# A change to a kernel

A Trainium2 kernel in raw Bass. Each change is traced through the code before it is run; then its result is given, and at the end why.

## The inputs

From the reference program:

~~~python
kernel_name = 'mk_gnn_preln_d1_gnn_r8_1a4c0d'
_drawn_inputs = setup_inputs
def setup_inputs(seed: int=0):
    np.random.seed(seed)
    _w = jnp.asarray
    def _rec_inputs():
        import jax
        import jax.numpy as jnp
        _gk = jax.random.key(seed)
        x = -0.0005121 + 1.001 * jax.random.normal(jax.random.fold_in(_gk, 1), (6250, 64), jnp.float32)
        _s = jax.random.randint(jax.random.fold_in(_gk, 2), (100000,), 0, 6250, jnp.int32)
        _d = jax.random.randint(jax.random.fold_in(_gk, 3), (100000,), 0, 6250, jnp.int32)
        _loop = jnp.arange(6250, dtype=jnp.int32)
        src = jnp.concatenate([_s, _d, _loop])
        dst = jnp.concatenate([_d, _s, _loop])
        _o = jnp.argsort(dst, stable=True)
        src = src[_o]
        dst = dst[_o]
        edge_attr_64 = -8.16379e-05 + 0.999858 * jax.random.normal(jax.random.fold_in(_gk, 12), (206250, 64), jnp.float32)
        return (x, src, dst, edge_attr_64)
    x, src, dst, edge_attr_64 = _rec_inputs()
    def _L0_gnn_setup():
        import jax, jax.numpy as jnp
        import numpy as np
        N_NODES = 6250
        N_EDGES = 200000
        HID = 64
        key = jax.random.key(seed)
        ks = jax.random.split(key, 8)
        node_feat = jax.random.normal(ks[0], (N_NODES, HID), dtype=jnp.float32)
        edge_feat = jax.random.normal(ks[1], (N_EDGES, HID), dtype=jnp.float32)
        src = jax.random.randint(ks[2], (N_EDGES,), 0, N_NODES, dtype=jnp.int32)
        dst = jax.random.randint(ks[3], (N_EDGES,), 0, N_NODES, dtype=jnp.int32)
        s1 = 1.0 / np.sqrt(HID)
        s2 = 1.0 / np.sqrt(2 * HID)
        W1 = jax.random.uniform(ks[4], (HID, 2 * HID), jnp.float32, -s1, s1)
        b1 = jax.random.uniform(ks[5], (2 * HID,), jnp.float32, -s1, s1)
        W2 = jax.random.uniform(ks[6], (2 * HID, HID), jnp.float32, -s2, s2)
        b2 = jax.random.uniform(ks[7], (HID,), jnp.float32, -s2, s2)
        return {'node_feat': node_feat, 'edge_feat': edge_feat, 'src': src, 'dst': dst, 'W1': W1, 'b1': b1, 'W2': W2, 'b2': b2}
    _L0_gnn_all = _L0_gnn_setup()
    _L0_gnn_in = {k: v for k, v in _L0_gnn_all.items() if k in ('W1', 'b1', 'W2', 'b2')}
    del _L0_gnn_all
    return {'x': x, 'src': src, 'dst': dst, 'edge_attr_64': edge_attr_64, 'L0_gnn_W1': _L0_gnn_in['W1'], 'L0_gnn_b1': _L0_gnn_in['b1'], 'L0_gnn_W2': _L0_gnn_in['W2'], 'L0_gnn_b2': _L0_gnn_in['b2']}
def setup_inputs(seed=0):
    import zlib
    import numpy as np
    out = dict(_drawn_inputs(seed))
    spreads = {}
    factors = {'L0_gnn_b1': 7.07, 'L0_gnn_b2': 3.761}
    for name, (base, spread) in spreads.items():
        noise = np.random.default_rng([zlib.crc32(name.encode()), seed]).standard_normal(out[name].shape)
        drawn = base * np.exp(spread * noise) if base else spread * noise
        out[name] = jnp.asarray(drawn.astype(out[name].dtype))
    for name, factor in factors.items():
        out[name] = (out[name] * factor).astype(out[name].dtype)
    return out
~~~

## The kernel

This version passes the check below. Parts that the changes do not touch are left out, as marked.

~~~python
import numpy as np
import concourse.bass as bass
from concourse import mybir
from contextlib import ExitStack
def build_gnn_layer(nc, x, src, dst, edge, w1, b1, w2, b2, out):
    f32, i32, bf16 = mybir.dt.float32, mybir.dt.int32, mybir.dt.bfloat16
    ALU = mybir.AluOpType
    ACT = mybir.ActivationFunctionType
    AX = mybir.AxisListType
    P = 128
    N, F = x.shape
    E = dst.shape[0]
    HID = w1.shape[1]
    EPS = 1e-5
    NT = -(-N // P)
    NLAST = N - (NT - 1) * P
    SLOTS = 64
    LAST = NT // 2
    DTS = LAST + 1
    HALF = 56
    assert NT % 2 == 1 and 2 * HALF >= NLAST and HALF % 8 == 0
    ROWP, STEP = 125, 66
# ... lines 23 to 25 left out
    assert ROWS * STEP == E
    ROWS_16, LAST_16 = 112, 96
    CK, KK, W = 18, 2, 24
    CHUNK = P * KK
# ... lines 30 to 50 stand in the diff
        if not first <= turn <= last:
            return range(0)
        n, t = last - first + 1, turn - first
        return range(number * t // n, number * (t + 1) // n)
    h_dram = nc.dram_tensor("h_rows", (P * NT, F), f32, kind="Internal").ap()
    comb_dram = nc.dram_tensor("comb_rows", (E + SLOTS, 2), i32, kind="Internal").ap()
    ctx = ExitStack()
    with ctx:
        def sb(name, shape, dt=f32):
            return ctx.enter_context(nc.sbuf_tensor(name, shape, dt))
        def ps(name, shape, dt=f32):
            return ctx.enter_context(nc.psum_tensor(name, shape, dt))
        def sem(name):
            return ctx.enter_context(nc.semaphore(name))
        x_sb = sb("x_sb", [P, NT, F])
        h_sb = sb("h_sb", [P, NT, F])
        h_parts = sb("h_parts", [P, NT, 3, F], bf16)
        counts = [sb(f"counts{b}", [P, NT, 2 * P], bf16) for b in range(2)]
        arena = [counts[b][:, :, :].rearrange("p s q -> p (s q)") for b in range(2)]
        edges = [sb(f"edges{b}", [P, CK, KK * F]) for b in range(SLOT_EDGES)]
        e_hot = [sb(f"e_hot{b}", [P, TILES_E, W]) for b in range(2)]
        lo_hot = [sb(f"lo_hot{b}", [P, BATCH, P], bf16) for b in range(2)]
        hi_hot = [sb(f"hi_hot{b}", [P, BATCH, HI], bf16) for b in range(2)]
        dst_sb = sb("dst_sb", [ROWP, PER + 1], i32)
        comb_sb = arena[0][0:ROWP, 0:4 * PER]
        src_sb = lo_hot[1][:, :, :].rearrange("p i w -> p (i w)")[0:ROWP, 0:2 * PER].bitcast(i32)
        a_eq = arena[0][0:ROWP, 4 * PER:4 * PER + PR * HI]
        assert 4 * PER + PR * HI <= NT * 2 * P and 2 * PER <= BATCH * P
        sq_sb = arena[1][:, 0:2 * NT * F].bitcast(f32).rearrange("p (t f) -> p t f", f=F)
        l_hot = arena[1][0:ROWP, 2 * NT * F:2 * NT * F + PR * P]
        a_lt = arena[1][0:ROWP, 2 * NT * F + PR * P:2 * NT * F + PR * (P + HI)]
        assert 2 * NT * F + PR * (P + HI) <= NT * 2 * P
        hi_i = edges[2][:, :, :].rearrange("p c e -> p (c e)")[0:ROWP, 0:PER].bitcast(i32)
        lo_i = edges[3][:, :, :].rearrange("p c e -> p (c e)")[0:ROWP, 0:PER].bitcast(i32)
        agg = arena[0].bitcast(f32)
# ... lines 86 to 97 left out
        rp_f = sb("rp_f", [P, NT + 1])
# ... lines 99 to 104 left out
        hi_m = [sb(f"hi_m{b}", [P, 2 * SLOTS], bf16) for b in range(2)]
# ... lines 106 to 110 left out
        tile_base = sb("tile_base", [2 * CK, 1])
        rel_sb = [sb(f"rel_sb{b}", [P, 2, CK, KK]) for b in range(2)]
        pad_sb = sb("pad_sb", [SLOTS, 2])
        low_row = sb("low_row", [P, 2, CK])
        win_tab = sb("win_tab", [P, 2, CK, W])
# ... lines 116 to 123 left out
        ident = wide[:, P - 1:2 * P - 1]
        next_a, next_b = wide[:, P:2 * P], wide[:, 0:P]
        ident_b = sb("ident_b", [P, P], bf16)
# ... lines 127 to 131 left out
        w1_sb = sb("w1_sb", [2 * F, HID])
        w2_sb = sb("w2_sb", [HID, F])
        b1_col = sb("b1_col", [HID, 1])
        b2_all = sb("b2_all", [P, F])
        agg_sb = sb("agg_sb", [P, 2 * P])
        hid_sb = sb("hid_sb", [P, 2 * P])
        o_sb = [sb(f"o_sb{b}", [P, 2, F]) for b in range(2)]
        far_w = sb("far_w", [P, 6])
        far_t = sb("far_t", [P, 6])
        far_d = sb("far_d", [P, 3, NT])
        far_c = sb("far_c", [P, 2, 2, CK])
        worst = sb("worst", [P, 1])
        flag_f = sb("flag_f", [1, 1])
        flag_i = sb("flag_i", [1, 1], i32)
        g_dst = sb("g_dst", [P, 1], i32)
        g_src = sb("g_src", [P, 1], i32)
        g_rel = sb("g_rel", [P, 1])
# ... lines 149 to 167 stand in the diff
        src_in = sem("src_in")
        x_zero = sem("x_zero")
        x_in = [sem(f"x_in{s}") for s in range(SLICES)]
        const_made, pool_step, dve_step = sem("const_made"), sem("pool_step"), sem("dve_step")
        split_made, comb_made, comb_out = sem("split_made"), sem("comb_made"), sem("comb_out")
        first_made, rows_found, rows_made_idx = sem("first_made"), sem("rows_found"), sem("rows_made_idx")
        mean_sub, squared, var_made, std_made = sem("mean_sub"), sem("squared"), sem("var_made"), sem("std_made")
        h_made, h_out, part_made, rest_made = sem("h_made"), sem("h_out"), sem("part_made"), sem("rest_made")
        rest_in_parts = sem("rest_in_parts")
        bias_added = sem("bias_added")
        rows_in = [sem("rows_in0"), sem("rows_in1")]
        below_made, cnt_made, rp_made = sem("below_made"), sem("cnt_made"), sem("rp_made")
        shifted, shift_made = sem("shifted"), sem("shift_made")
        idx_made, r0_set, r0_made = sem("idx_made"), sem("r0_set"), sem("r0_made")
        ell_in = [sem("ell_in0"), sem("ell_in1")]
        matched, turned, codes_made = sem("matched"), sem("turned"), sem("codes_made")
        hots_made, counted, copied = sem("hots_made"), sem("counted"), sem("copied")
        dst_rows_in = [sem("dst_rows_in0"), sem("dst_rows_in1")]
        rel_made, rel_turned, rel_copied, e_hots = sem("rel_made"), sem("rel_turned"), sem("rel_copied"), sem("e_hots")
        edges_in = [sem(f"edges_in{b}") for b in range(SLOT_EDGES)]
        edges_done, sums_done = sem("edges_done"), sem("sums_done")
# ... lines 189 to 196 stand in the diff
            def x_slice_dmas(s):
                return (CUTS[s] < NT - 1) + 2 * (CUTS[s + 1] == NT)
            row_groups = [slice(0, ROWS_16), slice(ROWS_16, ROWP)]
# ... lines 200 to 203 left out
            def _(sp):
                for rows in row_groups:
                    sp.dma_start(dst_sb[rows, 0:PER], edge_rows(dst)[rows, :]).then_inc(dst_in, 16)
                for rows in row_groups:
                    sp.dma_start(src_sb[rows, :], edge_rows(src)[rows, :]).then_inc(src_in, 16)
                for s in range(SLICES):
# ... lines 210 to 213 left out
                    if hi == NT:
                        sp.wait_ge(x_zero, 1)
                        for rows in last_groups:
                            sp.dma_start(x_sb[rows, NT - 1, :], x[(NT - 1) * P:N, :][rows, :]).then_inc(x_in[s], 16)
                def load_edges(t, first):
                    if t >= SLOT_EDGES:
                        sp.wait_ge(edges_done, t - SLOT_EDGES + 1)
                    for c in range(0, CK, CK // 2):
                        sp.dma_start(edges[t % SLOT_EDGES][:, c:c + CK // 2, :],
                                     edge[bass.ds(first + c * CHUNK, RANGE // 2), :].rearrange(
                                         "(c p k) f -> p c (k f)", p=P, k=KK)).then_inc(edges_in[t % SLOT_EDGES], 16)
                def load_dst_rows(j, h, first):
                    sp.dma_start(dst_rows[j % 2][h * CK:(h + 1) * CK, :],
                                 dst[bass.ds(first, RANGE)].rearrange("(c e) -> c e", e=CHUNK)
                                 ).then_inc(dst_rows_in[j % 2], 16)
                def store_rows(f):
                    sp.wait_ge(rows_added, f + 1)
                    if f < LAST:
                        sp.dma_start(out[2 * f * P:(2 * f + 2) * P, :].rearrange("(h p) f -> p h f", p=P),
                                     o_sb[f % 2][:, :, :]).then_inc(rows_out[f % 2], 16)
# ... lines 234 to 237 left out
                def load_weights():
                    sp.dma_start(w1_sb[0:F, :], w1[:, :]).then_inc(w_in, 16)
                    sp.dma_start(w1_sb[F:2 * F, :], w1[:, :]).then_inc(w_in, 16)
                    sp.dma_start(w2_sb[:, :], w2[:, :]).then_inc(w_in, 16)
                    sp.dma_start(b1_col[:, :], b1[:].rearrange("(p o) -> p o", o=1)).then_inc(w_in, 16)
                    sp.dma_start(b2_all[:, :], b2[:].rearrange("(o f) -> o f", o=1).to_broadcast([P, F])).then_inc(w_in, 16)
# ... lines 244 to 270 left out
                store_rows(DTS - 2)
                store_rows(DTS - 1)
                sp.wait_ge(h_out, 16)
                sp.wait_ge(rows_out[0], 16 * (LAST // 2 + 2))
                sp.wait_ge(rows_out[1], 16 * ((LAST + 1) // 2))
            @block.scalar
            def _(act):
# ... lines 278 to 286 left out
                for rows in row_groups:
                    act.dma_start(comb_dram[0:E, :].rearrange("(p e) w -> p (e w)", p=ROWP)[rows, :],
                                  comb_sb[rows, :].bitcast(i32)).then_inc(comb_out, 16)
                for s in range(SLICES):
                    at = slice(CUTS[s], CUTS[s + 1])
                    act.wait_ge(mean_sub, s + 1)
                    nc.scalar.activation(sq_sb[:, at, :], h_sb[:, at, :], ACT.Square).then_inc(squared, 1)
                def root():
                    act.wait_ge(var_made, SLICES)
                    nc.scalar.activation(std[:, :], var[:, :], ACT.Sqrt, bias=eps_col[:, 0:1],
                                         scale=1.0 / F).then_inc(std_made, 1)
# ... lines 298 to 301 left out
                    else:
                        act.wait_ge(rest_made, 1)
                        nc.scalar.copy(h_parts[:, :, 1, :], tops(rest_sb)).then_inc(part_made, 1)
# ... lines 305 to 313 stand in the diff
                    if j >= 2:
# ... lines 315 to 321 stand in the diff
                    if f >= 1:
                        act.wait_ge(hid_made, f)
                    cols = 2 * P if f < LAST else 2 * HALF
                    nc.scalar.copy(agg_sb[:, 0:cols], sum_ps[f % 2][:, 0:cols]).then_inc(agg_copied, 1)
                def relu(f):
                    act.wait_ge(hid_made, f + 1)
                    act.wait_ge(w_in, 80)
# ... lines 329 to 343 stand in the diff
                for j in range(DTS + 1):
                    f = j - 2
                    if f >= 0:
                        copy_agg(f)
                    if j == 0:
                        act.wait_ge(comb_out, 48)
                        act.wait_ge(rows_found, 1)
                    if j == 1:
# ... lines 352 to 364 stand in the diff
                relu(DTS - 1)
            @block.gpsimd
            def _(pool):
                steps = [0]
                def chain(instruction):
                    steps[0] += 1
                    instruction.then_inc(pool_step, 1)
                    pool.wait_ge(pool_step, steps[0])
# ... lines 373 to 376 left out
                chain(nc.gpsimd.memset(pad_sb[:, 1:2], FAR_NODE))
                nc.gpsimd.memset(rp_f[:, :], float(E))
# ... lines 379 to 381 left out
                chain(table(iota_hi[:, :], [[2, HI]], 0))
                pool.sem_inc(const_made, 1)
# ... lines 384 to 387 left out
                chain(table(node_f[:, :], [[P, NT + 1]], 0, 1))
                nc.gpsimd.tensor_scalar(node_f[:, NT:NT + 1], node_f[:, NT:NT + 1], float(HALF - P), None, ALU.add)
                chain(nc.gpsimd.affine_select(out=wide[:, :], in_=ones[:, :], compare_op=ALU.is_equal, fill=0.0,
                                              base=P - 1, pattern=[[-1, 2 * P]], channel_multiplier=1))
                chain(nc.gpsimd.tensor_copy(ident_b[:, :], ident))
                pool.sem_inc(const_made, 1)
                def edge_tables():
                    last_shift = float(NLAST - (31 * 4 + 16))
                    nc.gpsimd.tensor_scalar(tile_base[:, :], iota_p[0:2 * CK, :], float(CK), None, ALU.is_ge)
                    nc.gpsimd.tensor_scalar(low_row[:, 0, :], low_raw[:, 0:CK], 0.0, float(P - W), ALU.max, ALU.min)
                    chain(nc.gpsimd.tensor_scalar(low_row[:, 1, :], low_raw[:, 0:CK], last_shift, 0.0, ALU.add, ALU.max))
                    nc.gpsimd.tensor_scalar(tile_base[:, :], tile_base[:, :], float(P), None, ALU.mult)
                    chain(nc.gpsimd.tensor_scalar(low_row[:, 1, :], low_row[:, 1, :], float(P - W), None, ALU.min))
                    for v in range(2):
                        last = nc.gpsimd.tensor_tensor(
# ... lines 403 to 406 left out
                    pool.sem_inc(const_made, 1)
# ... lines 408 to 422 left out
                def gather_slots(j):
                    pool.wait_ge(idx_made, j + 1)
                    if j == LAST:
                        pool.wait_ge(shift_made, 1)
                    if j >= 2:
                        pool.wait_ge(turned, j - 1)
                    for h in range(2):
                        rows = HALF if j == LAST and h == 1 else P
# ... lines 431 to 435 left out
                def make_rel(j):
# ... lines 437 to 440 left out
                    nc.gpsimd.tensor_scalar(rel_rows[j % 2][0:n * CK, :], dst_rows[j % 2][0:n * CK, :],
                                            float(2 * j * P), tile_base[0:n * CK, 0:1],
                                            ALU.subtract, ALU.subtract).then_inc(rel_made, 1)
# ... lines 444 to 472 left out
            def _(dve):
                steps = [0]
                def chain(instruction):
                    steps[0] += 1
                    instruction.then_inc(dve_step, 1)
                    dve.wait_ge(dve_step, steps[0])
# ... lines 479 to 481 left out
                def subtract_mean(s):
                    at = slice(CUTS[s], CUTS[s + 1])
# ... lines 484 to 486 left out
                    nc.vector.tensor_tensor(h_sb[:, at, :], x_sb[:, at, :], per_node(mean, s),
                                            ALU.subtract).then_inc(mean_sub, 1)
                def variance(s):
                    at = slice(CUTS[s], CUTS[s + 1])
                    dve.wait_ge(squared, s + 1)
                    nc.vector.tensor_reduce(var[:, at], sq_sb[:, at, :], AX.X, ALU.add).then_inc(var_made, 1)
# ... lines 493 to 499 left out
                def find_rows():
# ... lines 501 to 504 left out
                    for values, source in ((first_af, first_a), (first_bf, first_b)):
                        last = nc.vector.tensor_copy(values[:, :, :],
# ... lines 507 to 522 left out
                def take_rows():
# ... lines 524 to 527 left out
                    chain(nc.vector.tensor_scalar(row_base[:, :], row_base[:, :], float(STEP), None, ALU.mult))
                def find_below(j):
                    n = tiles_in(j)
                    dve.wait_ge(rows_in[j % 2], 32 * (j // 2) + 16 * n)
                    nodes = node_f[:, 2 * j:2 * j + n].rearrange("p (h o) -> p h o", o=1)
                    nc.vector.tensor_tensor(below[j % 2][:, 0:n, :], g2[j % 2][:, 0:n, :],
                                            bc(nodes, [P, n, STEP]), ALU.is_lt).then_inc(below_made, 1)
                def count_below(j):
                    n = tiles_in(j)
# ... lines 537 to 539 left out
                def rest_of_h():
                    dve.wait_ge(h_made, SLICES)
                    nc.vector.tensor_tensor(rest_sb, h_sb[:, :, :], tops(h_sb), ALU.subtract).then_inc(rest_made, 1)
                def rest_of_rest():
                    dve.wait_ge(rest_made, 1)
                    nc.vector.tensor_tensor(h_parts[:, :, 2, :], rest_sb, tops(rest_sb), ALU.subtract
                                            ).then_inc(rest_in_parts, 1)
                def set_pointers(j):
                    n = tiles_in(j)
# ... lines 549 to 551 left out
                    nc.vector.tensor_tensor(rp_f[:, 2 * j:2 * j + n], cnt[j % 2][:, 0:n], row_base[:, 2 * j:2 * j + n],
                                            ALU.add).then_inc(rp_made, 1)
                def match(j):
                    dve.wait_ge(ell_in[j % 2], 32 * (j // 2 + 1))
                    if j >= 2:
                        dve.wait_ge(turned, j - 1)
                    words = ell[j % 2][:, :, :, :].rearrange("p h s w -> p (h s w)")
                    nodes, his = words.bitcast(f32)[:, 1::2], words.bitcast(bf16)[:, 1::4]
                    for h in range(2):
                        at = slice(h * SLOTS, (h + 1) * SLOTS)
                        col = 2 * j + h
                        last = nc.vector.scalar_tensor_tensor(out=hi_m[j % 2][:, at], in0=nodes[:, at],
                                                              scalar=node_f[:, col:col + 1], in1=his[:, at],
# ... lines 565 to 576 stand in the diff
                            bc(table_ap.rearrange("p (o a t) -> p o a t", o=1, t=2), [P, pairs, width // 2, 2]),
                            bc(codes[j % 2][:, which, first:first + pairs, :].rearrange("p i (o t) -> p i o t", o=1),
                               [P, pairs, width // 2, 2]), ALU.is_equal)
                    one(lo_hot[n % 2][:, 0:pairs, :], iota_lo[:, :], 0, P)
                    one(hi_hot[n % 2][:, 0:pairs, :], iota_hi[:, :], 1, HI).then_inc(hots_made, 1)
                def edge_hots(m, h):
                    dve.wait_ge(rel_copied, m + 1)
# ... lines 584 to 586 left out
                    nc.vector.tensor_tensor(
                        e_hot[h][:, :, :].rearrange("p (c k) w -> p c k w", k=KK),
                        bc(win_tab[:, m // LAST, :, :].rearrange("p c (o w) -> p c o w", o=1), [P, CK, KK, W]),
                        bc(rel_sb[m % 2][:, h, :, :].rearrange("p c (k o) -> p c k o", o=1), [P, CK, KK, W]),
                        ALU.is_equal).then_inc(e_hots, 1)
                def add_rows(f):
                    n = tiles_in(f)
                    dve.wait_ge(rows_made, f + 1)
                    dve.wait_ge(bias_added, f + 1)
# ... lines 596 to 602 stand in the diff
                    nc.vector.memset(far_t[:, 5:6], 0.0)
                    for v in range(2):
                        nc.vector.tensor_scalar(far_c[:, v, 0, :], low_row[:, v, :], float(W - 1), iota_p[:, 0:1],
                                                ALU.add, ALU.is_lt)
                        last = nc.vector.tensor_scalar(far_c[:, v, 1, :], low_row[:, v, :], iota_p[:, 0:1], None, ALU.is_le)
                    chain(last)
                    chain(nc.vector.tensor_reduce(far_t[:, 1:5], far_c[:, :, :, :], AX.X, ALU.add))
                    nc.vector.tensor_scalar(far_t[:, 1:5:2], far_t[:, 1:5:2], -float(CHUNK), None, ALU.mult)
# ... lines 611 to 623 stand in the diff
                    chain(nc.vector.tensor_copy(far_w[:, 3:5], far_d[:, 1:3, NT - 1]))
                    chain(nc.vector.tensor_tensor(far_w[:, :], far_w[:, :], far_t[:, :], ALU.subtract))
                    nc.vector.tensor_reduce(worst[:, :], far_w[:, :], AX.X, ALU.max).then_inc(worst_made, 1)
                def make_flag():
                    dve.wait_ge(worst_turned, 1)
                    chain(nc.vector.tensor_reduce(flag_f[:, :], worst_ps[0:1, :], AX.X, ALU.max))
                    chain(nc.vector.tensor_scalar(flag_f[:, :], flag_f[:, :], 0.0, 1.0, ALU.max, ALU.min))
                    nc.vector.tensor_copy(flag_i[:, :], flag_f[:, :]).then_inc(flag_made, 1)
# ... lines 632 to 648 left out
                for j in range(DTS):
                    for b in range(batches_of(j)):
                        hots(j, b)
                        if j == 0 and b == 0:
                            rest_of_h()
                        if j == 0 and b == 2:
                            rest_of_rest()
                        if b == 0 and j >= 1:
# ... lines 657 to 667 stand in the diff
                            count_below(j + 2)
                        if b == (2 if j + 2 < LAST else 1) and j + 2 < DTS:
                            set_pointers(j + 2)
                edge_hots(DTS - 1, 0)
                limits()
                how_far()
                add_rows(DTS - 2)
                make_flag()
                add_rows(DTS - 1)
            @block.tensor
            def _(pe):
                pe.wait_ge(first_made, 1)
                for k in range(PR):
                    nc.tensor.matmul(row_ps, l_hot[:, k * P:(k + 1) * P], a_eq[:, k * HI:k * HI + NT],
                                     start=(k == 0), stop=False, skip_group_check=True)
                for k in range(PR):
                    last = nc.tensor.matmul(row_ps, ones_b[0:ROWP, :], a_lt[:, k * HI:k * HI + NT],
                                            start=False, stop=(k == PR - 1), skip_group_check=True)
                last.then_inc(rows_found, 1)
                pe.wait_ge(const_made, 2)
                def turn_codes(j):
# ... lines 689 to 722 stand in the diff
                    return 2 * P if m < LAST else 2 * HALF
                parts = h_parts[:, :, :, :].rearrange("p s a f -> p s (a f)")
                def high_sums(m, his):
                    cols = sum_cols(m)
                    for s in his:
                        nc.tensor.matmul(sum_ps[m % 2][:, 0:cols], parts[:, s, 0:2 * F],
                                         counts[m % 2][:, s, 0:cols], start=(s == 0), stop=False,
                                         skip_group_check=True)
                def low_sums(m, his):
                    cols = sum_cols(m)
                    for s in his:
                        half = slice(s % 2 * F, s % 2 * F + F)
                        last = nc.tensor.matmul(sum_ps[m % 2][half, 0:cols], parts[:, s, 2 * F:3 * F],
                                                counts[m % 2][:, s, 0:cols], start=False, stop=False,
                                                skip_group_check=True)
                    return last
                def edge_sums(m, h, tiles):
                    t = 2 * m + h
                    for i in tiles:
                        c, k = i // KK, i % KK
                        if i == 0:
                            pe.wait_ge(edges_in[t % SLOT_EDGES], 32 * (t // SLOT_EDGES + 1))
                            pe.wait_ge(e_hots, t + 1)
                        low = h * P + lows[m // LAST][c]
                        half = slice(k * F, (k + 1) * F)
                        last = nc.tensor.matmul(sum_ps[m % 2][half, low:low + W],
                                                edges[t % SLOT_EDGES][:, c, k * F:(k + 1) * F], e_hot[h][:, i, :],
                                                start=False, stop=False, skip_group_check=True)
                        if i == TILES_E - 1:
                            last.then_inc(edges_done, 1)
                raw = [31 * (c // 4) + 8 * (c % 4) - 8 for c in range(CK)]
                lows = [[min(max(r, 0), P - W) for r in raw],
                        [min(max(r + NLAST - (31 * 4 + 16), 0), P - W) for r in raw]]
                def hidden(f):
                    cols = 2 * P if f < LAST else 2 * HALF
# ... lines 758 to 777 stand in the diff
                            if f == 0:
                                pe.wait_ge(w_in, 80)
                            hidden(f)
                        if f >= 0 and v == 1:
                            rows(f)
# ... lines 783 to 819 stand in the diff
                              skip_runtime_bounds_check_because="made as 0 or 1")
        g_cleared, g_in, g_gath, g_hots, g_sums, g_adds, g_cols, g_turn = [
            sem(s) for s in ("g_cleared", "g_in", "g_gathered", "g_hot_made", "g_summed", "g_added", "g_col_made", "g_turn")]
        g_hid, g_relu, g_rows, g_out_made, g_out = [
            sem(s) for s in ("g_hid_made", "g_relu_made", "g_rows_made", "g_out_made", "g_out")]
# ... lines 825 to 830 left out
        with nc.If(anew):
            with nc.Block() as block:
# ... lines 833 to 850 left out
                def _(pool):
                    def gather(n):
                        pool.wait_ge(g_in, n * 48 + 48)
                        pool.sem_inc(g_turn, 1)
# ... lines 855 to 861 left out
                def _(dve):
# ... lines 863 to 865 left out
                    def windows(n):
                        with dve.Fori(0, NT) as w:
# ... lines 868 to 873 left out
                            part = agg[0:F, bass.ds(w * P, P)]
                            nc.vector.tensor_tensor(part, part, sum_ps[0][0:F, 0:P], ALU.add).then_inc(g_adds, 1)
# ... lines 876 to 878 left out
                    nc.vector.memset(agg[0:F, :], 0.0).then_inc(g_adds, 1)
# ... lines 880 to 890 left out
                def _(pe):
                    def tile(n):
                        with pe.Fori(0, NT) as w:
                            pe.wait_ge(g_gath, n * 16 + 16)
                            pe.wait_ge(g_hots, n * NT + w + 1)
                            nc.tensor.matmul(sum_ps[0][0:F, 0:P], g_msg[:, 0, :], g_hot[:, :], start=True, stop=False)
                            nc.tensor.matmul(sum_ps[0][0:F, 0:P], g_msg[:, 1, :], g_hot[:, :],
# ... lines 898 to 901 left out
            with nc.Block() as block:
                @block.tensor
                def _(pe):
                    for t in range(NT):
# ... lines 906 to 922 stand in the diff
                    for t in range(NT):
                        n = rows_in_tile(t)
# ... lines 925 to 931 stand in the diff
                    for t in range(NT):
                        n = rows_in_tile(t)
                        sp.wait_ge(g_out_made, t + 1)
                        sp.dma_start(out[t * P:t * P + n, :], o_sb[0][0:n, 0, :]).then_inc(g_out, 16)
# ... lines 936 to 949 left out
~~~

## The check

Each version is built for the chip and then run in the instruction-level simulator with its race detector on. The run must end, and the outputs must be finite and agree with the reference within bounds. A version can fail by a data race, a semaphore race, a deadlock, NaN or inf, wrong values, a read of memory that it has not written, or a refusal by the build. The simulator fills memory that was never written with NaN and refuses most reads of bytes that still belong to an earlier tile.

## Change 1, to the kernel above

~~~diff
--- before.py
+++ after.py
@@ -30,21 +30,31 @@
     RANGE = CK * CHUNK
     SLOT_EDGES = 4
     TILES_E = CK * KK
-    BATCH = 32
+    BATCH = 26
+    ROUNDS, STEPS = 5, 15
     HI = 50
     FAR_NODE = -1.0
+    BATCHES = [[26, 26, 26, 25, 25], [19, 19, 18]]
+    assert sum(BATCHES[0]) == P and sum(BATCHES[1]) == HALF and max(BATCHES[0]) == BATCH
+    def batches_of(j):
+        return len(BATCHES[j // LAST])
+    def batch_pairs(j, b):
+        return BATCHES[j // LAST][b]
+    def batch_first(j, b):
+        return sum(BATCHES[j // LAST][:b])
+    def batch_index(j, b):
+        return ROUNDS * j + b
     def steps_of(j):
-        return 16 if j < LAST else HALF // 8
+        return 3 * batches_of(j)
     def step_index(j, u):
-        return 16 * j + u
-    def batches_of(j):
-        return 4 if j < LAST else 2
-    def batch_pairs(j, b):
-        return BATCH if j < LAST or b == 0 else HALF - BATCH
-    def batch_end(n):
-        if n < 4 * LAST:
-            return 4 * n + 3
-        return 16 * LAST + (3 if n == 4 * LAST else HALF // 8 - 1)
+        return STEPS * j + u
+    def step_pairs(j, u):
+        pairs = batch_pairs(j, u // 3)
+        cuts = [-(-pairs * k // 3) for k in range(4)]
+        return cuts[u % 3], cuts[u % 3 + 1]
+    def counted_after(n):
+        j = min(n // ROUNDS, LAST)
+        return step_index(j, 3 * (n - ROUNDS * j) + 2) + 1
     def tiles_in(j):
         return 2 if j < LAST else 1
     def share(number, first, last, turn):
@@ -149,19 +159,21 @@
         g_far = sb("g_far", [P, 1])
         g_hot = sb("g_hot", [P, P])
         g_msg = sb("g_msg", [P, 2, F])
-        count_ps = [ps(f"count_ps{b}", [P, 2, 512]) for b in range(2)]
+        count_ps = [ps(f"count_ps{b}", [P, 2, 512]) for b in range(3)]
         sum_ps = [ps(f"sum_ps{b}", [P, 512]) for b in range(2)]
-        head_ps = ps("head_ps", [P, 512])
-        hid_ps = head_ps[:, 0:2 * P]
-        out_ps = head_ps[:, 2 * P:2 * P + 2 * F]
-        turn_ps = ps("turn_ps", [P, 512])
-        codes_ps = turn_ps[:, 0:P].bitcast(bf16)
-        rel_ps = turn_ps[:, P:P + KK * 2 * CK]
-        row_ps = turn_ps[:, 208:208 + NT]
-        shift_ps = turn_ps[:, 260:261]
-        next_ps = turn_ps[:, 264:264 + NT]
-        base_ps = turn_ps[:, 320:320 + NT]
-        worst_ps = turn_ps[:, 376:376 + P]
+        def hid_ps(f):
+            return sum_ps[f % 2][:, 0:2 * P]
+        def out_ps(f):
+            return sum_ps[f % 2][:, 2 * P:2 * P + 2 * F]
+        def codes_ps(j):
+            return sum_ps[(j + 1) % 2][:, 3 * P:4 * P].bitcast(bf16)
+        def rel_ps(j):
+            return sum_ps[j % 2][:, 0:KK * 2 * CK]
+        row_ps = sum_ps[0][:, 0:NT]
+        shift_ps = sum_ps[LAST % 2][:, 260:261]
+        next_ps = sum_ps[LAST % 2][:, 264:264 + NT]
+        base_ps = sum_ps[LAST % 2][:, 320:320 + NT]
+        worst_ps = sum_ps[(LAST + 1) % 2][:, 3 * P:4 * P]
         SLICES = 4
         CUTS = [NT * s // SLICES for s in range(SLICES + 1)]
         dst_in, next_in, w_in = sem("dst_in"), sem("next_in"), sem("w_in")
@@ -189,8 +201,8 @@
         agg_copied, hid_made, relu_made = sem("agg_copied"), sem("hid_made"), sem("relu_made")
         rows_made, rows_added = sem("rows_made"), sem("rows_added")
         rows_out = [sem("rows_out0"), sem("rows_out1")]
-        far_found, worst_made, worst_turned, flag_made = (
-            sem("far_found"), sem("worst_made"), sem("worst_turned"), sem("flag_made"))
+        far_found, far_read, worst_made, worst_turned, flag_made = (
+            sem("far_found"), sem("far_read"), sem("worst_made"), sem("worst_turned"), sem("flag_made"))
         def bc(ap, shape):
             return ap.to_broadcast(shape)
         with nc.Block() as block:
@@ -305,9 +317,9 @@
                 def take_codes(j):
                     act.wait_ge(turned, j + 1)
                     if j >= 2:
-                        act.wait_ge(hots_made, 4 * (j - 1))
+                        act.wait_ge(hots_made, batch_index(j - 1, 0))
                     nc.scalar.copy(codes[j % 2][:, :, :, :],
-                                   bc(codes_ps.rearrange("p (c i o) -> p c i o", c=2, o=1), [P, 2, P, 2])
+                                   bc(codes_ps(j).rearrange("p (c i o) -> p c i o", c=2, o=1), [P, 2, P, 2])
                                    ).then_inc(codes_made, 1)
                 def take_rel(j):
                     act.wait_ge(rel_turned, j + 1)
@@ -315,7 +327,7 @@
                         act.wait_ge(e_hots, 2 * (j - 1))
                     used = tiles_in(j) * CK
                     nc.scalar.copy(rel_sb[j % 2][:, :, :, :].rearrange("p h c k -> p k (h c)")[:, :, 0:used],
-                                   rel_ps.rearrange("p (k r) -> p k r", k=KK)[:, :, 0:used]).then_inc(rel_copied, 1)
+                                   rel_ps(j).rearrange("p (k r) -> p k r", k=KK)[:, :, 0:used]).then_inc(rel_copied, 1)
                 def copy_agg(f):
                     act.wait_ge(sums_done, f + 1)
                     act.wait_ge(edges_done, min(2 * f + 2, NT))
@@ -329,15 +341,17 @@
                     if f >= 1:
                         act.wait_ge(rows_made, f)
                     cols = 2 * P if f < LAST else 2 * HALF
-                    nc.scalar.activation(hid_sb[:, 0:cols], hid_ps[:, 0:cols], ACT.Relu,
+                    nc.scalar.activation(hid_sb[:, 0:cols], hid_ps(f)[:, 0:cols], ACT.Relu,
                                          bias=b1_col[:, 0:1]).then_inc(relu_made, 1)
                 def copy_counts(j, u):
                     g = step_index(j, u)
                     act.wait_ge(counted, g + 1)
                     half = P if j < LAST else HALF
+                    a, b = step_pairs(j, u)
+                    first = batch_first(j, u // 3)
                     nc.scalar.copy(
-                        counts[j % 2][:, :, 0:2 * half].rearrange("p s (h i) -> p h s i", h=2)[:, :, :, 8 * u:8 * u + 8],
-                        count_ps[g % 2][:, :, 0:8 * NT].rearrange("p h (i s) -> p h s i", s=NT)).then_inc(copied, 1)
+                        counts[j % 2][:, :, 0:2 * half].rearrange("p s (h i) -> p h s i", h=2)[:, :, :, first + a:first + b],
+                        count_ps[u % 3][:, :, 0:(b - a) * NT].rearrange("p h (i s) -> p h s i", s=NT)).then_inc(copied, 1)
                 root()
                 take_codes(0)
                 take_part(0)
@@ -352,13 +366,13 @@
                         act.wait_ge(rest_in_parts, 1)
                     for u in range(steps_of(j) if j < DTS else 0):
                         copy_counts(j, u)
-                        if u == 1 and f >= 0:
+                        if u == 2 and f >= 0:
                             relu(f)
-                        if j == 0 and u == 7:
+                        if j == 0 and u == 8:
                             take_part(1)
-                        if u == min(7, steps_of(j) - 1):
+                        if u == 8:
                             take_rel(j)
-                        if u == 9 and j + 1 < DTS:
+                        if u == 8 and j + 1 < DTS:
                             take_codes(j + 1)
                 relu(DTS - 2)
                 copy_agg(DTS - 1)
@@ -565,12 +579,12 @@
                                                               op0=ALU.not_equal, op1=ALU.add)
                     last.then_inc(matched, 1)
                 def hots(j, b):
-                    n = 4 * j + b
+                    n = batch_index(j, b)
                     pairs = batch_pairs(j, b)
-                    first = b * BATCH
+                    first = batch_first(j, b)
                     dve.wait_ge(codes_made, j + 1)
                     if n >= 2:
-                        dve.wait_ge(counted, batch_end(n - 2) + 1)
+                        dve.wait_ge(counted, counted_after(n - 2))
                     def one(out_ap, table_ap, which, width):
                         return nc.vector.tensor_tensor(
                             out_ap.rearrange("p i (a t) -> p i a t", t=2),
@@ -596,7 +610,7 @@
                     if f >= 2:
                         dve.wait_ge(rows_out[f % 2], 16 * (f // 2))
                     nc.vector.tensor_tensor(o_sb[f % 2][:, 0:n, :],
-                                            out_ps[:, 0:n * F].rearrange("p (h f) -> p h f", f=F),
+                                            out_ps(f)[:, 0:n * F].rearrange("p (h f) -> p h f", f=F),
                                             x_sb[:, 2 * f:2 * f + n, :], ALU.add).then_inc(rows_added, 1)
                 def limits():
                     nc.vector.memset(far_t[:, 0:1], float(SLOTS))
@@ -611,13 +625,14 @@
                     chain(nc.vector.tensor_scalar(far_t[:, 2:5:2], far_t[:, 2:5:2], float(CHUNK), None, ALU.mult))
                 def how_far():
                     dve.wait_ge(far_found, 1)
+                    nc.vector.tensor_tensor(far_d[:, 0, :], next_ps, rp_f[:, 0:NT], ALU.subtract)
+                    chain(nc.vector.tensor_tensor(far_d[:, 1, :], base_ps, rp_f[:, 0:NT], ALU.subtract))
+                    dve.sem_inc(far_read, 1)
                     dve.wait_ge(h_out, 16)
                     dve.wait_ge(next_in, 32)
                     nc.vector.memset(far_w[:, :], 0.0)
                     chain(nc.vector.tensor_tensor(out_of_order, dst_sb[:, 0:PER], dst_sb[:, 1:PER + 1], ALU.is_gt))
                     nc.vector.tensor_reduce(far_w[0:ROWP, 5:6], out_of_order, AX.X, ALU.max)
-                    nc.vector.tensor_tensor(far_d[:, 0, :], next_ps, rp_f[:, 0:NT], ALU.subtract)
-                    chain(nc.vector.tensor_tensor(far_d[:, 1, :], base_ps, rp_f[:, 0:NT], ALU.subtract))
                     chain(nc.vector.tensor_tensor(far_d[:, 2, :], far_d[:, 0, :], far_d[:, 1, :], ALU.subtract))
                     nc.vector.tensor_reduce(far_w[:, 0:1], far_d[:, 0, :], AX.X, ALU.max)
                     nc.vector.tensor_reduce(far_w[:, 1:3], far_d[:, 1:3, 0:NT - 1], AX.X, ALU.max)
@@ -657,11 +672,11 @@
                             edge_hots(j - 1, 0)
                         if b == 1 and j >= 1:
                             edge_hots(j - 1, 1)
-                        if b == 1 and j + 1 < DTS:
+                        if b == 2 and j + 1 < DTS:
                             match(j + 1)
-                        if b == 1 and j >= 2:
+                        if b == min(3, batches_of(j) - 1) and j >= 2:
                             add_rows(j - 2)
-                        if b == 3 and j == LAST - 2:
+                        if b == 4 and j == LAST - 2:
                             dve.wait_ge(shifted, 1)
                             nc.vector.tensor_copy(ell_idx[LAST % 2][0:HALF, 1:2], shift_ps[0:HALF, :]).then_inc(shift_made, 1)
                         if b == (1 if j + 2 < LAST else 0) and j + 2 < DTS:
@@ -689,34 +704,35 @@
                     pe.wait_ge(matched, j + 1)
                     if j >= 1:
                         pe.wait_ge(codes_made, j)
-                        pe.wait_ge(rel_copied, j)
+                    if j >= 3:
+                        pe.wait_ge(rows_added, j - 2)
                     los = ell[j % 2][:, :, :, :].rearrange("p h s w -> p (h s w)").bitcast(bf16)[:, 0::4]
-                    nc.tensor.transpose(codes_ps[:, 0:P], los, ident_b[:, :])
-                    nc.tensor.transpose(codes_ps[:, P:2 * P], hi_m[j % 2][:, :], ident_b[:, :]).then_inc(turned, 1)
+                    nc.tensor.transpose(codes_ps(j)[:, 0:P], los, ident_b[:, :])
+                    nc.tensor.transpose(codes_ps(j)[:, P:2 * P], hi_m[j % 2][:, :], ident_b[:, :]).then_inc(turned, 1)
                 def turn_rel(j):
                     n = tiles_in(j) * CK
                     pe.wait_ge(rel_made, j + 1)
                     if j >= 1:
                         pe.wait_ge(rel_copied, j)
-                    if j == LAST - 1:
-                        pe.wait_ge(shift_made, 1)
+                    if j >= 2:
+                        pe.wait_ge(rows_added, j - 1)
                     for k in range(KK):
-                        last = nc.tensor.transpose(rel_ps[:, k * 2 * CK:k * 2 * CK + n],
+                        last = nc.tensor.transpose(rel_ps(j)[:, k * 2 * CK:k * 2 * CK + n],
                                                    rel_rows[j % 2][0:n, k:CHUNK:KK], ident[0:n, 0:n])
                     last.then_inc(rel_turned, 1)
                 def count(j, u):
                     g = step_index(j, u)
-                    n = 4 * j + u // 4
-                    if u % 4 == 0:
+                    n = batch_index(j, u // 3)
+                    if u % 3 == 0:
                         pe.wait_ge(hots_made, n + 1)
-                    if g >= 2:
-                        pe.wait_ge(copied, g - 1)
-                    for i in range(8):
-                        at = u % 4 * 8 + i
+                    if g >= 3:
+                        pe.wait_ge(copied, g - 2)
+                    a, b = step_pairs(j, u)
+                    for i in range(b - a):
                         for h in range(2):
                             rows = slice(h * SLOTS, (h + 1) * SLOTS)
-                            last = nc.tensor.matmul(count_ps[g % 2][:, h, i * NT:(i + 1) * NT],
-                                                    lo_hot[n % 2][rows, at, :], hi_hot[n % 2][rows, at, 0:NT],
+                            last = nc.tensor.matmul(count_ps[u % 3][:, h, i * NT:(i + 1) * NT],
+                                                    lo_hot[n % 2][rows, a + i, :], hi_hot[n % 2][rows, a + i, 0:NT],
                                                     start=True, stop=True)
                     last.then_inc(counted, 1)
                 def sum_cols(m):
@@ -758,20 +774,23 @@
                     pe.wait_ge(agg_copied, f + 1)
                     if f >= 1:
                         pe.wait_ge(rows_added, f)
-                    nc.tensor.matmul(hid_ps[:, 0:cols], w1_sb[:, :], agg_sb[:, 0:cols],
+                    nc.tensor.matmul(hid_ps(f)[:, 0:cols], w1_sb[:, :], agg_sb[:, 0:cols],
                                      start=True, stop=True).then_inc(hid_made, 1)
                 def rows(f):
                     pe.wait_ge(relu_made, f + 1)
                     for h in range(tiles_in(f)):
                         n = P if f < LAST else NLAST
-                        last = nc.tensor.matmul(out_ps[0:n, h * F:(h + 1) * F], hid_sb[:, h * P:h * P + n], w2_sb[:, :],
+                        last = nc.tensor.matmul(out_ps(f)[0:n, h * F:(h + 1) * F], hid_sb[:, h * P:h * P + n], w2_sb[:, :],
                                                 start=True, stop=True)
                     last.then_inc(rows_made, 1)
+                HIGH = [0, 20, 20, 40, 40, 49]
+                LOW = [0, 0, 5, 5, 17, 49]
+                assert HIGH[-1] == NT and LOW[-1] == NT
                 turn_codes(0)
                 for j in range(DTS + 1):
                     m, f = j - 1, j - 2
-                    for v in range(8):
-                        for u in (2 * v, 2 * v + 1):
+                    for v in range(ROUNDS):
+                        for u in range(3 * v, 3 * v + 3):
                             if j < DTS and u < steps_of(j):
                                 count(j, u)
                         if f >= 0 and v == 0:
@@ -783,37 +802,45 @@
                         if m >= 0:
                             if v == 0:
                                 pe.wait_ge(copied, step_index(m, 0) + steps_of(m))
+                                pe.wait_ge(rel_copied, m + 1)
+                                pe.wait_ge(codes_made, min(m + 2, DTS))
                                 if m == 0:
                                     pe.wait_ge(part_made, 2)
                                     pe.wait_ge(rest_in_parts, 1)
                                 if m >= 2:
                                     pe.wait_ge(agg_copied, m - 1)
-                            if v % 2 == 0:
-                                high_sums(m, share(NT, 0, 3, v // 2))
-                            else:
-                                last = low_sums(m, share(NT, 0, 3, v // 2))
-                                if v == 7:
-                                    last.then_inc(sums_done, 1)
-                                if v // 4 < tiles_in(m):
-                                    edge_sums(m, v // 4, share(TILES_E, v // 4 * 2, v // 4 * 2 + 1, v // 2))
-                        if v == 3 and j < DTS:
+                                if m == LAST - 2:
+                                    pe.wait_ge(shift_made, 1)
+                                if m == LAST:
+                                    pe.wait_ge(far_read, 1)
+                            high_sums(m, range(HIGH[v], HIGH[v + 1]))
+                            if v % 2 == 1 and v // 2 < tiles_in(m):
+                                edge_sums(m, v // 2, range(TILES_E))
+                            if LOW[v] < LOW[v + 1]:
+                                last = low_sums(m, range(LOW[v], LOW[v + 1]))
+                            if v == ROUNDS - 1:
+                                last.then_inc(sums_done, 1)
+                        if v == 2 and j < DTS:
                             turn_rel(j)
-                        if v == 4 and j + 1 < DTS:
+                        if v == 2 and j + 1 < DTS:
                             turn_codes(j + 1)
-                        if j == LAST - 2 and v == 6:
+                        if j == LAST - 2 and v == 3:
                             pe.wait_ge(rp_made, DTS)
                             pe.wait_ge(codes_made, LAST)
+                            pe.wait_ge(rel_copied, LAST - 1)
                             nc.tensor.matmul(shift_ps[0:P - HALF, :], ident[:, HALF:P], rp_f[:, NT - 1:NT],
                                              start=True, stop=True).then_inc(shifted, 1)
-                        if j == LAST and v == 4:
+                        if j == LAST and v == 3:
                             pe.wait_ge(r0_set, LAST)
                             pe.wait_ge(rel_copied, DTS)
                             nc.tensor.matmul(next_ps, next_a, rp_f[:, 0:NT], start=True, stop=False)
                             nc.tensor.matmul(next_ps, next_b, rp_f[:, 1:NT + 1], start=False, stop=True)
                             nc.tensor.matmul(base_ps, ones[0:1, 0:P], r0_f[0:1, :], start=True, stop=True
                                              ).then_inc(far_found, 1)
-                pe.wait_ge(worst_made, 1)
-                nc.tensor.transpose(worst_ps[0:1, :], worst[:, 0:1], ident).then_inc(worst_turned, 1)
+                        if j == DTS and v == 2:
+                            pe.wait_ge(worst_made, 1)
+                            pe.wait_ge(rows_added, DTS - 1)
+                            nc.tensor.transpose(worst_ps[0:1, :], worst[:, 0:1], ident).then_inc(worst_turned, 1)
                 hidden(DTS - 1)
                 rows(DTS - 1)
         anew = nc.values_load(flag_i[0:1, 0:1], min_val=0, max_val=1,
@@ -906,17 +933,17 @@
                         n = rows_in_tile(t)
                         if t >= 1:
                             pe.wait_ge(g_out_made, t)
-                        nc.tensor.matmul(hid_ps[:, 0:n], w1_sb[0:F, :], agg[0:F, t * P:t * P + n],
+                        nc.tensor.matmul(hid_ps(1)[:, 0:n], w1_sb[0:F, :], agg[0:F, t * P:t * P + n],
                                          start=True, stop=True).then_inc(g_hid, 1)
                         pe.wait_ge(g_relu, t + 1)
-                        nc.tensor.matmul(out_ps[0:n, 0:F], hid_sb[:, 0:n], w2_sb[:, :],
+                        nc.tensor.matmul(out_ps(1)[0:n, 0:F], hid_sb[:, 0:n], w2_sb[:, :],
                                          start=True, stop=True).then_inc(g_rows, 1)
                 @block.scalar
                 def _(act):
                     for t in range(NT):
                         n = rows_in_tile(t)
                         act.wait_ge(g_hid, t + 1)
-                        nc.scalar.activation(hid_sb[:, 0:n], hid_ps[:, 0:n], ACT.Relu,
+                        nc.scalar.activation(hid_sb[:, 0:n], hid_ps(1)[:, 0:n], ACT.Relu,
                                              bias=b1_col[:, 0:1]).then_inc(g_relu, 1)
                 @block.vector
                 def _(dve):
@@ -925,7 +952,7 @@
                         dve.wait_ge(g_rows, t + 1)
                         if t >= 1:
                             dve.wait_ge(g_out, 16 * t)
-                        nc.vector.tensor_tensor(o_sb[0][0:n, 0, :], out_ps[0:n, 0:F],
+                        nc.vector.tensor_tensor(o_sb[0][0:n, 0, :], out_ps(1)[0:n, 0:F],
                                                 x_sb[0:n, t, :], ALU.add).then_inc(g_out_made, 1)
                 @block.sync
                 def _(sp):
~~~

### Trace

1. The hunks, in order.
- Constants: `BATCH` goes 32 to 26. New `ROUNDS`, `STEPS`, `BATCHES`, `batch_first`, `batch_index`, `step_pairs`, `counted_after`.
- PSUM: `count_ps` grows to three two-bank tensors. `head_ps` and `turn_ps` disappear. `hid_ps`, `out_ps`, `codes_ps`, `rel_ps`, `row_ps`, `shift_ps`, `next_ps`, `base_ps` and `worst_ps` become views of `sum_ps`.
- Semaphore `far_read` is added.
- Scalar queue: `take_codes`, `take_rel`, `relu` and `copy_counts` use the new views. `relu` is at u 2, `take_part(1)`, `take_rel` and `take_codes` at u 8.
- Vector queue: `hots` indices, `add_rows` source and place, `match` at b 2, the shift copy at b 4, earlier reads in `how_far`.
- Tensor queue: waits in `turn_codes` and `turn_rel`, three steps per batch, new `HIGH`/`LOW`, both turns at v 2, and moved shift, next and worst writes.
- Fallback: views from `sum_ps[1]`.

2. Sizes. NT = 49, LAST = 24, DTS = 25, NLAST = 106. PSUM takes 3*2 + 2 = 8 banks, exactly the eight available. The batch sums are 26*3 + 25*2 = 128 and 19+19+18 = 56. PER is 206250/125 = 1650, so the alias `src_sb` needs 3300 of 26*128 = 3328 columns. It fits.

3. Does a step overrun its bank? For 26 pairs the cuts are 0, 9, 18, 26; for 25 they are 0, 9, 17, 25; for 19, 0, 7, 13, 19; for 18, 0, 6, 12, 18. The widest is 9*49 = 441 of 512 columns. The copy writes `first + a:first + b`, tiling 0..127 or 0..55. Both operands are indexed `a + i` in a batch buffer of at most 26. All in bounds.

4. Do counts and slots agree? Steps are 15 per round, then 9, so g % 3 = u % 3. `pe.wait_ge(copied, g - 2)` frees the step three back. `counted_after(n - 2)` for n = 2 is `counted` 3, and for n = 5 (n-2 = 3) it is 12, the end of batch 3. For n = 122, n-2 = 120 gives j = 24 and 363. `take_codes(j)` waits for `hots_made` 5(j-1), which covers every read of `codes` by round j-2. These values are consistent.

5. Bank occupancy. In round j, let B = `sum_ps[j % 2]`. The sums of m = j-1 use the other bank. B holds `hid_ps(j-2)` at 0:256, `out_ps(j-2)` at 256:384, `rel_ps(j)` at 0:72, and `codes_ps(j+1)` at 384:512, because (j+2) % 2 = j % 2. No `start=True` from these can clear the open sum group's bits.

6. Head of the round in B. `hidden(f)` waits for `agg_copied` f+1. `relu` waits for `hid_made`, `rows` waits for `relu_made`, and `add_rows` waits for `rows_made`. Then `turn_rel(j)` waits for `rows_added` j-1, which is f+1. For j = 2 that is 1, and for j = 24 it is 23. Each change of engine on B has its wait here.

7. Question: may `turn_codes(j+1)` write B while Scalar reads `rel_ps(j)` from it? At v = 2 the Tensor queue runs `turn_rel(j)`, then `turn_codes(j + 1)`. Take j = 0: `turn_rel(0)` writes `sum_ps[0][:, 0:72]` and raises `rel_turned` to 1. Scalar's `take_rel(0)` waits for 1, reads `sum_ps[0]` and raises `rel_copied` to 1. `turn_codes(1)` writes `sum_ps[0][:, 384:512]` after waiting for `matched` 2 and `codes_made` 1. The block lost `pe.wait_ge(rel_copied, j)`, which with j = 1 would have demanded that copy. In its place is `rows_added`, from j >= 3.

8. Could another wait imply it? `codes_made` 1 comes from `take_codes(0)`, before the copy loop. `matched` 2 comes from `match(1)`, issued by Vector after `hots(0, 2)`, whose waits are `codes_made` 1 and `counted_after(0)` = 3; `match` waits on `ell_in`. Pool's gather waits on `idx_made`. Among the printed lines, `rel_copied` 1 is first needed by `edge_hots(0, 0)`, in Vector's round 1, behind `match(1)`. So no chain leads from `take_rel(0)` to `turn_codes(1)`.

A middle round, j = 10: `rows_added` 9 concerns `out_ps(8)`, `codes_made` 11 is from `take_codes(10)` in round 9, and `matched` 12 needs at most `rel_copied` 10 through `edge_hots(9, ...)`. `take_rel(10)` gives 11. In the last such round, j = 23, `turn_codes(24)` reaches at most `rel_copied` 23 and not 24. The pair is unordered in every round 0 to 23.

9. Do disjoint columns excuse it? The Trainium skill's PSUM page says that a TensorE write and a ScalarE read in one bank and quadrant collide even at different addresses. Both accesses span all 128 partitions or most of them: the transposes write 128 partitions and the copy reads 128. They share bank B and all quadrants. Scalar may well reach its read only after `copy_counts(j, 8)`, when the two short transposes are likely over, but that is timing and no semaphore establishes it.

10. Do the sums enter B safely? At v = 0, `rel_copied` m+1, `codes_made` min(m+2, 25), `shift_made` for m = 22 and `far_read` for m = 24 cover earlier readers. The shift write at j = 22 waits for `codes_made` 24 and `rel_copied` 23. The next/base write at j = 24 waits for `rel_copied` 25. These close.

11. Sum coverage. `HIGH` gives 0:20, 20:40, 40:49; `LOW` gives 0:5, 5:17, 17:49. Edge tiles enter at v 1 and 3, after s = 0 opened the group over all columns used. `sums_done` follows the last low matmul. Values hold.

12. Any cycle? At v 2 the Tensor queue waits for `rows_added` j-1. Vector needs `hots(j, 3)`, which waits for batch 1's count, and `rows_made` from v 1. Both precede. At j = 24 `add_rows(22)` sits at b 2. At j = 25, `worst_made` depends on `far_found` from round 24, and `rows_added` 24 on rows made at v 1. `worst_ps` is in bank 1, `how_far` reads bank 0. No cycle. Who orders the `row_ps` reads and sets `r0_set` stands in omitted lines.

13. Fallback: `hid_ps(1)` and `out_ps(1)` share a bank, but `g_relu` and `g_out_made` alternate the engines. Closed.

14. Weighing: arithmetic, slots and progress look right. The one fault is step 8's missing order between Scalar's read of `rel_ps(j)` and Tensor's write of `codes_ps(j+1)` in the same bank, present from round 0. The forecast is a race report on that PSUM bank; values would probably be right if the detector looked at bytes alone.

Verdict before the run: it fails with a data race (chance of passing: 15 in 100).

### Result

The version failed with a data race.

~~~text
PsumBankConflict: PSUM bank conflict (core 0): PE WRITE(sum_ps0) and the earlier Activation READ(sum_ps0) both use PSUM bank 6, partitions 0-31, and nothing orders them: the earlier instruction is Activation instruction #24 and engine PE is only synchronized with Activation instructions through #19.
Prior Instruction I-1112 : ACT TensorCopy wait:S[rel_turned]>=1 out=[dt.float32@rel_sb0_set:[[72, 128], [1, 2], [2, 36]]] in=[dt.float32@sum_ps0_set:[[512, 128], [1, 72]]]  update:S[rel_copied]++1
Current Instruction I-4188 :  PE Matmult wait:S[codes_made]>=1 out=[dt.bfloat16@sum_ps0_set+768:[[1024, 128], [1, 128]]] in=[dt.bfloat16@ident_b_set:[[128, 128], [1, 128]], dt.bfloat16@ell1_set:[[512, 128], [4, 128]]] start_tensor_calc=True stop_tensor_calc=True is_transpose=True tile_size=(128, 128) tile_position=(0, 0) 
~~~

## Trying a fix

Steps 7 and 8 found it: I-1112 is `take_rel(0)`, raising `rel_copied`; I-4188 is `turn_codes(1)`, held by `codes_made` 1 alone (Activation #19, the read #24). Both use bank 6, `sum_ps0`. The removed `rel_copied` wait must return; `turn_codes` covers every round.

~~~diff
--- before.py
+++ after.py
@@ -705,4 +705,5 @@
                     if j >= 1:
                         pe.wait_ge(codes_made, j)
+                        pe.wait_ge(rel_copied, j)
                     if j >= 3:
                         pe.wait_ge(rows_added, j - 2)
~~~

`turn_codes(j)` shares its bank with `rel_ps(j - 1)`, whose copy is the `rel_copied` increment numbered j, so each pair is ordered. No cycle: `turn_rel(j - 1)` and steps 6 to 8 precede the wait, and `take_rel` precedes `take_codes` on Scalar. No space is added. The other printed bank handovers have waits; the remaining risk is a later conflict involving omitted lines, such as readers of `row_ps`. Chance of passing: 83 in 100.

The patched version passed the check.

The pass confirms that the restored wait cures the order between `take_rel(j)` and `turn_codes(j + 1)`; the patched version was not run on a chip. It gives up one overlap: the Tensor queue now holds until that copy is done. The packed banks and the three-step batches stay. "`codes_made` 1 alone" is false: `turn_codes(1)` also has `pe.wait_ge(matched, j + 1)`, though that gave no order with the copy. Nor can Activation #19 be the copy behind `codes_made` 1: after `take_codes(0)` Scalar issues nine `copy_counts` and `take_part(1)` before `take_rel(0)`, which is #24. Counted back from #24, #19 fits `copy_counts(0, 5)`, for which `count(0, 8)` waits with `copied` 6.

## Why change 1 failed

The deciding rule is on the Trainium skill's PSUM page: two engines in one bank and quadrant collide even at different addresses. Before the change both views lay in `turn_ps`, one bank as well, and `pe.wait_ge(rel_copied, j)` in `turn_codes` protected them.

By that page an overlap on the chip raises `PSUM_COLLISION` and can corrupt the read. Whether the two overlap in time is not run.

The trace in hindsight. The forecast of a race was right. Steps 7 and 8 decided it: they name the pair, the removed wait, and the absence of any chain to `rel_copied` 1. Recounted: the bank total 8, the cuts, 441 columns, `counted_after` 3, 12 and 363, and rounds 0 to 23. The pass of the patched version, which differs only in the one wait, settles for the simulator the doubts on progress, sums and the build of the fallback in steps 10 to 13. The fallback's execution is not shown by any message. Step 12 left the orders of the `row_ps` reads and `r0_set` to omitted lines.

To carry over. When PSUM views move between banks or a wait on another engine is dropped, check each pair of accesses by two different engines to one bank and quadrant, reads and writes alike, for a wait that orders them, whatever the columns.
